# A change to a kernel

A Trainium2 kernel in raw Bass. Each change is traced through the code before it is run; then its result is given, and at the end why.

## The inputs

From the reference program:

~~~python
kernel_name = 'mk_conv_preact_d1_conv_nchw128_r4_0f927a'
~~~

The reference program's inputs, by name, type and shape:

~~~text
x: float32 [2, 32, 64, 64]
L0_conv_e0b0c1: float32 [32, 32, 3, 3]
L0_conv_e0b0c2: float32 [32, 32, 3, 3]
L0_conv_e0b1c1: float32 [32, 32, 3, 3]
L0_conv_e0b1c2: float32 [32, 32, 3, 3]
L0_conv_e1b0c1: float32 [32, 32, 3, 3]
L0_conv_e1b0c2: float32 [32, 32, 3, 3]
L0_conv_e1b0ds: float32 [32, 32, 1, 1]
L0_conv_e1b1c1: float32 [32, 32, 3, 3]
L0_conv_e1b1c2: float32 [32, 32, 3, 3]
L0_conv_e2b0c1: float32 [32, 32, 3, 3]
L0_conv_e2b0c2: float32 [32, 32, 3, 3]
L0_conv_e2b0ds: float32 [32, 32, 1, 1]
L0_conv_e2b1c1: float32 [32, 32, 3, 3]
L0_conv_e2b1c2: float32 [32, 32, 3, 3]
L0_conv_dec0w: float32 [32, 32, 2, 2]
L0_conv_dec1w: float32 [32, 32, 2, 2]
~~~

## The kernel

This version passes the check below. Parts that the changes do not touch are left out, as marked.

~~~python
from contextlib import ExitStack
from concourse import mybir
F32 = mybir.dt.float32
F32R = mybir.dt.float32r
BF16 = mybir.dt.bfloat16
ACT = mybir.ActivationFunctionType
ALU = mybir.AluOpType
IMAGES, CH, SIDE = 2, 32, 64
P = 4 * CH
BLOCKS = [SIDE // 2, SIDE // 4, SIDE // 8]
FRONT = [2, 2, 1]
EVEN_ROWS = [f + b + 1 for f, b in zip(FRONT, BLOCKS)]
EVEN_COLS = [38, 22, 12]
ODD_ROWS = [b + 1 for b in BLOCKS]
ODD_COLS = [BLOCKS[0] + 1, BLOCKS[1] + 2, BLOCKS[2] + 2]
FLAT_PITCH = BLOCKS[0] + 1
FLAT = (BLOCKS[0] + 2) * FLAT_PITCH + 2
ODD0_PITCH = 36
BN_SCALE = float(1.0 / (1.0 + 0.001) ** 0.5)
GN_EPS = 1e-5
BANK = 512
BANKS = 8
STATS = 6
STATS_ROWS = [(0, 10), (10, 12), (22, 10)]
VALUES = STATS * len(STATS_ROWS)
NORM_ROWS = [(0, 12), (12, 20)]
WARM_UP = [18, 11]
FILL = 2
LEAD = 1
LAST_ORDER = [(0, 0), (1, 0), (2, 0), (0, 1), (1, 1), (3, 0), (2, 1), (3, 1), (4, 0), (5, 0), (6, 0), (4, 1), (5, 1),
              (7, 0), (6, 1), (7, 1)]
RAW_SLOTS = 4
RELU_SLOTS = 4
WEIGHTS = [
# ... lines 35 to 41 left out
STAGE_NAMES = [w[0] for w in WEIGHTS if not w[0].endswith("ds")]
STAGE = {name: s for s, name in enumerate(STAGE_NAMES)}
W_INDEX = {name: k for k, (name, _, _) in enumerate(WEIGHTS)}
WHOLE = [(1, 1), (1, 2), (2, 1), (2, 2), (0, 0)]
SIDES = [(0, 0, 2 * CH, 2 * CH, (0, 1)), (0, 2 * CH, 2 * CH, 2 * CH, (0, 2)),
         (1, 0, CH, CH, (1, 0)), (1, CH, 3 * CH, CH, (1, 0)),
         (1, 2 * CH, CH, CH, (2, 0)), (1, 3 * CH, 3 * CH, CH, (2, 0))]
SIDES_BY_ACT = {(1, 0): 2, (1, 1): 2, (2, 0): 3, (2, 1): 2}
class Stage:
    def __init__(self, name, kind, level, rows, residual=None, shortcut=None):
        self.name, self.kind, self.level, self.rows = name, kind, level, rows
        self.residual, self.shortcut = residual, shortcut
        self.together = level == 2 or kind in ("dec0", "dec1")
        self.direct = level > 0
        self.from_bank = self.direct and kind == "even"
        if kind in ("dec0", "dec1"):
            self.total = 2 if kind == "dec0" else 8
            return
        self.total = ODD_ROWS[level] if kind in ("odd", "down") else BLOCKS[level]
STAGES = [
# ... lines 62 to 76 left out
SPLIT_ROWS = 2 * ODD_ROWS[1] + 1
SPLIT_COLS = 20
RELU_WIDTH = STAGES[0].rows * ODD_COLS[0] + 1
class Piece:
    def __init__(self, stage, index, images, row, rows):
        self.stage, self.index, self.images, self.row, self.rows = stage, index, images, row, rows
def cut_pieces():
    pieces = []
    for s, stage in enumerate(STAGES):
        for images in [range(IMAGES)] if stage.together else [range(i, i + 1) for i in range(IMAGES)]:
            for row in range(0, stage.total, stage.rows):
                pieces.append(Piece(s, len(pieces), images, row, min(stage.rows, stage.total - row)))
    return pieces
PIECES = cut_pieces()
def last_piece(stage, images, last_row):
    return max(p.index for p in PIECES if p.stage == stage and p.images[0] <= images[-1]
               and images[0] <= p.images[-1] and p.row <= last_row)
def last_row_read(piece):
    stage = STAGES[piece.stage]
    end = piece.row + piece.rows - 1
    if stage.kind == "odd":
        return min(end, BLOCKS[stage.level] - 1)
    if stage.kind == "down":
        return min(2 * end, BLOCKS[stage.level - 1] - 1)
    if stage.kind == "even":
        return end + 1
    return BLOCKS[2] - 1 if stage.kind == "dec0" else piece.row // 4
def build(nc, x, consts, weights, out):
    ctx = ExitStack()
    with ctx:
        def sb(name, shape, dt=F32):
            return ctx.enter_context(nc.sbuf_tensor(name, shape, dt))
        def sem(name):
            return ctx.enter_context(nc.semaphore(name))
# ... lines 111 to 116 left out
        split0 = sb("split0", [P, 2, IMAGES, 2, SPLIT_ROWS, SPLIT_COLS], F32R)
        even = [None] + [sb(f"even{v}", [P, 2, IMAGES, EVEN_ROWS[v], EVEN_COLS[v]], F32R) for v in (1, 2)]
# ... lines 119 to 131 left out
        corner = [corner1, corner2[:]]
# ... lines 133 to 148 left out
        psum = ctx.enter_context(nc.psum_tensor("psum", [P, BANKS, BANK], F32))
        const_loaded = sem("const_loaded")
        eye_loaded = sem("eye_loaded")
        x_loaded = [[sem(f"x_loaded{i}_{h}") for h in range(len(STATS_ROWS))] for i in range(IMAGES)]
        w_loaded = [sem(f"w_loaded_{n}") for n, _, _ in WEIGHTS]
        zeros_set = sem("zeros_set")
# ... lines 155 to 169 left out
        w_lo_first = sem("w_lo_first")
        w_lo = sem("w_lo")
        summed = sem("summed")
        relu_ready = sem("relu_ready")
        hi_ready = sem("hi_ready")
        lo_ready = sem("lo_ready")
        lo_kept = sem("lo_kept")
        hi_direct = sem("hi_direct")
        lo_direct = sem("lo_direct")
        up_lo_second = sem("up_lo_second")
        sides_by_act = sem("sides_by_act")
        sides_by_dve = sem("sides_by_dve")
        corner_ready = sem("corner_ready")
        skip1_ready = sem("skip1_ready")
        skip0_scaled = sem("skip0_scaled")
        skip0_added = sem("skip0_added")
        skip0_ready = sem("skip0_ready")
        result_ready = sem("result_ready")
        stored = sem("stored")
        def wait_w_lo(engine, k):
            if k == 0:
                engine.wait_ge(w_lo_first, 2)
            else:
                engine.wait_ge(w_lo, k)
        def even_inside(level, half, images, row, rows):
            f, b = FRONT[level], BLOCKS[level]
            at = even[level][:, half, images[0]:images[-1] + 1, f + row:f + row + rows, f:f + b]
            return at if len(images) > 1 else at[:, 0]
        def flat_inside(half, images, row, rows):
            start = (row + 1) * FLAT_PITCH + 1
            lines = flat0[:, half, images[0], start:start + rows * FLAT_PITCH]
            return lines.rearrange("p (r c) -> p r c", c=FLAT_PITCH)[:, :, 0:BLOCKS[0]]
        def split_inside(half, image, row, rows):
            return split0[:, half, image, :, row + 2:row + 2 + rows, 1:1 + BLOCKS[1]]
        def made_by(piece, half):
            stage = STAGES[piece.stage]
            if piece is DEC0[1] and half:
                return up_lo_second
            if stage.direct:
                return lo_direct if half else hi_direct
            if half == 0:
                return hi_ready
            return lo_ready if stage.residual is None else lo_kept
        def wait_half(engine, index, half):
            signal = made_by(PIECES[index], half)
            engine.wait_ge(signal, sum(made_by(p, half) is signal for p in PIECES[:index + 1]))
        def wait_relu(engine, index):
            if STAGES[PIECES[index].stage].from_bank:
                wait_half(engine, index, 1)
            else:
                engine.wait_ge(relu_ready, sum(not STAGES[p.stage].from_bank for p in PIECES[:index + 1]))
        def bank_of(piece):
            return psum[:, piece.index % BANKS, :]
        def blocks_in(flat, piece):
            stage = STAGES[piece.stage]
            cols = ODD_COLS[stage.level] if stage.kind in ("odd", "down") else BLOCKS[stage.level]
            count = len(piece.images)
            if count == 1:
                return flat[:, 0:piece.rows * cols].rearrange("p (r c) -> p r c", c=cols)
            return flat[:, 0:count * piece.rows * cols].rearrange("p (i r c) -> p i r c", i=count, c=cols)
        def fp32_of(piece):
            if STAGES[piece.stage].kind == "dec0":
                return relu[:, piece.index % RELU_SLOTS, 0:256]
            if STAGES[piece.stage].residual is not None:
                return block0[:, piece.images[0], piece.row:piece.row + piece.rows, :]
            return blocks_in(relu[:, piece.index % RELU_SLOTS, :], piece)
        def split_of(piece, half):
            stage = STAGES[piece.stage]
            if stage.kind == "dec0":
                return up[:, half, piece.row]
            if stage.kind in ("odd", "down"):
                at = odd[stage.level][:, half, piece.images[0]:piece.images[-1] + 1,
                                      piece.row:piece.row + piece.rows, :]
                return at if len(piece.images) > 1 else at[:, 0]
            if stage.name == "e0b0c2":
                return flat_inside(half, piece.images, piece.row, piece.rows)
            if stage.name == "e0b1c2":
                return split_inside(half, piece.images[0], piece.row, piece.rows)
            return even_inside(stage.level, half, piece.images, piece.row, piece.rows)
        def up_lo(engine, piece, signal):
            wait_relu(engine, piece.index)
            wait_half(engine, piece.index, 0)
            engine.tensor_tensor(split_of(piece, 1), fp32_of(piece), split_of(piece, 0).bitcast(F32),
                                 ALU.subtract).then_inc(signal, 1)
        def side_copy(level, image, copy):
            side, to, start, count, (sy, sx) = copy
            f = FRONT[level - 1] - 2
            if level == 1:
                source = split0[start:start + count, :, image, sx % 2, sy:sy + 2 * ODD_ROWS[1] - 1:2,
                                sx // 2:sx // 2 + ODD_COLS[1]]
            else:
                source = even[level - 1][start:start + count, :, image, f + sy:f + sy + 2 * ODD_ROWS[level] - 1:2,
                                         f + sx:f + sx + 2 * ODD_COLS[level] - 1:2]
            return sides[level][to:to + count, side, :, image], source.bitcast(F32)
        def source_of_level(level, image):
            return last_piece(STAGE["e0b1c2" if level == 1 else "e1b1c2"], [image], BLOCKS[level - 1] - 1)
        LEVEL0 = [p for p in PIECES if STAGES[p.stage].level == 0 and STAGES[p.stage].kind != "dec1"]
        LAST = [p for p in PIECES if STAGES[p.stage].kind == "dec1"]
        DEC0 = [p for p in PIECES if STAGES[p.stage].kind == "dec0"]
        spare = result[:].rearrange("p n c -> p (n c)")
        scaled = spare[:, 0:4 * P].rearrange("p (m c) -> p m c", m=4)
        eye = spare[:, 4 * P:5 * P]
        spread = spare[:, 5 * P:5 * P + IMAGES * 4 * VALUES].rearrange("p (i q s) -> p i q s", i=IMAGES, q=4)
        block = ctx.enter_context(nc.Block())
        @block.sync
        def _(sp):
            def load_x(image):
                for n, (row, rows) in enumerate(STATS_ROWS):
                    sp.dma_start(x_sb[:, image, row:row + rows, :],
                                 x[:, image, row:row + rows, :]).then_inc(x_loaded[image][n], 16)
            load_x(0)
            sp.dma_start(same_channel[:], consts[:, 0:P + 4]).then_inc(const_loaded, 16)
            for k, (name, products, _) in enumerate(WEIGHTS):
                if k >= RAW_SLOTS:
                    wait_w_lo(sp, k - RAW_SLOTS)
                sp.dma_start(raw[:, k % RAW_SLOTS, 0:products, :], weights[k][:]).then_inc(w_loaded[k], 16)
                if k == 0:
                    load_x(1)
                if k == 1:
                    sp.dma_start(eye, consts[:, P + 4:]).then_inc(eye_loaded, 16)
            stores = [(0, 1), (1, 1), (2, 2), (4, 2), (6, 2)]
            for first, count in stores:
                sp.wait_ge(result_ready, first + count)
                sp.dma_start(out[:, first:first + count], result[:, first:first + count]).then_inc(stored, 16)
            sp.wait_ge(stored, 16 * len(stores))
        @block.gpsimd
        def _(pool):
            first = FLAT_PITCH + 1
            every = flat0.bitcast(F32).rearrange("p h i n -> p (h i) n")
            pool.memset(every[:, :, 0:first], 0.0)
            pool.memset(every[:, :, BLOCKS[0] * FLAT_PITCH + first - 1:], 0.0)
            pool.memset(every[:, :, first - 1 + FLAT_PITCH:BLOCKS[0] * FLAT_PITCH + 1:FLAT_PITCH],
                        0.0).then_inc(zeros_set, 1)
            planes = split0[:].bitcast(F32).rearrange("p h i b r c -> p (h i b) r c")
            pool.memset(planes[:, :, 0:2, :], 0.0)
            pool.memset(planes[:, :, 2 + BLOCKS[0]:, :], 0.0)
            pool.memset(planes[:, :, 2:2 + BLOCKS[0], 0:1], 0.0)
            pool.memset(planes[:, :, 2:2 + BLOCKS[0], 1 + BLOCKS[1]:], 0.0).then_inc(zeros_set, 1)
            for v in (1, 2):
                f, b = FRONT[v], BLOCKS[v]
                maps = even[v][:].bitcast(F32).rearrange("p h i r c -> p (h i) r c")
                pool.memset(maps[:, :, 0:f, :], 0.0)
                pool.memset(maps[:, :, f + b:, :], 0.0)
                pool.memset(maps[:, :, f:f + b, 0:f], 0.0)
                pool.memset(maps[:, :, f:f + b, f + b:], 0.0).then_inc(zeros_set, 1)
            pool.wait_ge(w_scaled, 1)
            pool.wait_ge(w_hi, 1)
            for half in range(2):
                at = slice(2 * half, 2 * half + 2)
                pool.tensor_tensor(w_sb[0][:, 1, at], scaled[:, at], w_sb[0][:, 0, at].bitcast(F32),
                                   ALU.subtract).then_inc(w_lo_first, 1)
            for image in range(IMAGES):
                row, rows = NORM_ROWS[1]
                pool.wait_ge(norm_ready, (image + 1) * len(NORM_ROWS))
                pool.wait_ge(norm_hi, image + 1)
                pool.tensor_tensor(flat_inside(1, [image], row, rows), normed[:, image, row:row + rows, :],
                                   flat_inside(0, [image], row, rows).bitcast(F32),
                                   ALU.subtract).then_inc(norm_lo, 1)
            for piece in LEVEL0:
                if STAGES[piece.stage].residual is None:
                    wait_half(pool, piece.index, 0)
                    pool.tensor_tensor(split_of(piece, 1), fp32_of(piece), split_of(piece, 0).bitcast(F32),
                                       ALU.subtract).then_inc(lo_ready, 1)
            for image in range(IMAGES):
                wait_half(pool, last_piece(STAGE["e1b0c1"], [image], 0), 1)
                pool.wait_ge(skip0_scaled, image + 1)
                pool.tensor_tensor(normed[:, image], normed[:, image], x_sb[:, image], ALU.add).then_inc(skip0_added, 1)
            wait_half(pool, source_of_level(2, IMAGES - 1), 1)
            for q in range(4):
                i, j = q // 2, q % 2
                hi, lo = [even_inside(1, half, range(IMAGES), 0, BLOCKS[1])[:, :, i::2, j::2].bitcast(F32)
                          for half in range(2)]
                last = pool.tensor_tensor(skip1[:, i, :, j], hi, lo, ALU.add)
            last.then_inc(skip1_ready, 1)
            up_lo(pool, DEC0[1], up_lo_second)
        @block.scalar
        def _(act):
            def weights_hi(k):
                _, products, scale = WEIGHTS[k]
                act.wait_ge(w_loaded[k], 16)
                act.activation(w_sb[k][:, 0], raw[:, k % RAW_SLOTS, 0:products, :], ACT.Copy,
                               scale=scale).then_inc(w_hi, 1)
            def gather_corners(level, image, quadrants=range(4)):
                f, b = FRONT[level - 1], BLOCKS[level - 1]
                for q in quadrants:
                    i, j = q // 2, q % 2
                    if level == 1:
                        source = split0[0:CH, :, image, j, 2 + i:2 + b:2, 1:1 + BLOCKS[1]]
                    else:
                        source = even[level - 1][0:CH, :, image, f + i:f + b:2, f + j:f + b:2]
                    target = corner[level - 1][CH * q:CH * q + CH, :, image]
                    last = act.activation(target, source.bitcast(F32), ACT.Copy)
                if quadrants[-1] == 3:
                    last.then_inc(corner_ready, 1)
            def gather_sides(level, image):
                wait_half(act, source_of_level(level, image), 1)
                for copy in SIDES[:SIDES_BY_ACT[level, image]]:
                    target, source = side_copy(level, image, copy)
                    last = act.activation(target, source, ACT.Copy)
                last.then_inc(sides_by_act, 1)
            act.wait_ge(ground_set, 1)
            act.activation(scratch[:, 0, 7:8], eps4[:, 0:1], ACT.Sqrt)
            weights_hi(0)
            for image in range(IMAGES):
                act.wait_ge(moments_ready, image + 1)
                act.activation(scratch[:, image, 0:1], moments[:, image, 1:2], ACT.Sqrt,
                               bias=eps4[:, 0:1], scale=4.0).then_inc(deviation, 1)
                if image == 0:
                    act.activation(scaled, raw[:, 0, 0:4, :], ACT.Copy, scale=BN_SCALE).then_inc(w_scaled, 1)
                act.wait_ge(scale_ready, image + 1)
                if image == 0:
                    act.wait_ge(zeros_set, 1)
                row, rows = NORM_ROWS[1]
                act.activation(flat_inside(0, [image], row, rows), x_sb[:, image, row:row + rows, :],
                               ACT.Identity, bias=scratch[:, image, 6:7],
                               scale=scratch[:, image, 5:6]).then_inc(norm_hi, 1)
            act.wait_ge(eye_loaded, 16)
            act.activation(eye_r[:], eye, ACT.Copy).then_inc(eye_ready, 1)
            for piece in LEVEL0:
                wait_relu(act, piece.index)
                whole = fp32_of(piece)
                if STAGES[piece.stage].name == "e0b1c2":
                    whole = whole.rearrange("p r (c b) -> p b r c", b=2)
                act.activation(split_of(piece, 0), whole, ACT.Relu).then_inc(hi_ready, 1)
                if piece.index + 1 < len(WEIGHTS):
                    weights_hi(piece.index + 1)
                if piece is LEVEL0[-3]:
                    gather_sides(1, 0)
                if piece is LEVEL0[-2]:
                    gather_corners(1, 0, range(0, 2))
            def scale_skip0(image):
                act.activation(normed[:, image], block0[:, image], ACT.Relu, scale=BN_SCALE).then_inc(skip0_scaled, 1)
            scale_skip0(0)
            gather_sides(1, 1)
            gather_corners(1, 0, range(2, 4))
            gather_corners(1, 1)
            scale_skip0(1)
            for image in range(IMAGES):
                gather_sides(2, image)
                gather_corners(2, image)
            for image in range(IMAGES):
                act.wait_ge(skip0_added, image + 1)
                for q in range(4):
                    for i in range(2):
                        row = 2 * i + q // 2
                        source = normed[:, image, row::4, q % 2::2].rearrange("p a (b j) -> p a j b", j=2)
                        target = skip0[:, 4 * i + q, image].rearrange("p j a b -> p a j b")
                        last = act.activation(target, source, ACT.Copy)
                last.then_inc(skip0_ready, 1)
        @block.vector
        def _(dve):
            steps = [0]
            def step(instruction):
                steps[0] += 1
                instruction.then_inc(norm_step, 1)
                dve.wait_ge(norm_step, steps[0])
            def weights_lo(k):
                _, products, scale = WEIGHTS[k]
                dve.wait_ge(w_hi, k + 1)
                dve.scalar_tensor_tensor(out=w_sb[k][:, 1], in0=raw[:, k % RAW_SLOTS, 0:products, :], scalar=scale,
                                         in1=w_sb[k][:, 0].bitcast(F32), op0=ALU.mult,
                                         op1=ALU.subtract).then_inc(w_lo, 1)
            def norm(image):
                for n, (row, rows) in enumerate(STATS_ROWS):
                    dve.wait_ge(x_loaded[image][n], 16)
                    last = dve.bn_stats(stats[:, image, STATS * n:STATS * (n + 1)], x_sb[:, image, row:row + rows, :])
# ... lines 436 to 458 left out
                for n, (row, rows) in enumerate(NORM_ROWS):
                    dve.tensor_scalar(normed[:, image, row:row + rows, :], x_sb[:, image, row:row + rows, :], mean,
                                      s[:, 5:6], ALU.subtract, ALU.mult).then_inc(norm_ready, 1)
                    if n == 0:
                        dve.wait_ge(norm_ready, image * len(NORM_ROWS) + 1)
                        dve.wait_ge(norm_hi_first, image + 1)
                        dve.tensor_tensor(flat_inside(1, [image], row, rows), normed[:, image, row:row + rows, :],
# ... lines 466 to 469 left out
            def masks(levels):
# ... lines 471 to 484 left out
                step(last)
            def side_copies(level, image, first, count):
                for copy in SIDES[first:first + count]:
                    last = dve.tensor_copy(*side_copy(level, image, copy))
                if first + count == len(SIDES):
                    last.then_inc(sides_by_dve, 1)
            masks([0])
            norm(0)
            norm(1)
            masks([1, 2])
            for piece in PIECES[:DEC0[0].index]:
                stage = STAGES[piece.stage]
                image, rows = piece.images[0], slice(piece.row, piece.row + piece.rows)
                dve.wait_ge(summed, piece.index + 1)
                sums = blocks_in(bank_of(piece), piece)
                if stage.residual is None and not stage.from_bank and piece.index >= RELU_SLOTS:
# ... lines 501 to 504 left out
                for target, signal in ([(split_of(piece, 0), hi_direct)] if stage.direct else []) + \
# ... lines 506 to 514 left out
                    else:
                        last = dve.tensor_scalar(target, sums, 0.0, None, ALU.max)
                    last.then_inc(signal, 1)
                if 0 < piece.index < len(WEIGHTS):
                    weights_lo(piece.index)
# ... lines 520 to 522 left out
                if stage.direct:
                    if not stage.from_bank:
                        wait_relu(dve, piece.index)
                    wait_half(dve, piece.index, 0)
                    lo, hi = split_of(piece, 1), split_of(piece, 0).bitcast(F32)
                    if stage.from_bank:
                        for one in range(len(piece.images)) if len(piece.images) > 1 else [slice(None)]:
                            last = dve.scalar_tensor_tensor(out=lo[:, one], in0=sums[:, one], scalar=0.0,
                                                            in1=hi[:, one], op0=ALU.max, op1=ALU.subtract)
                        last.then_inc(lo_direct, 1)
                    else:
                        dve.tensor_tensor(lo, fp32_of(piece), hi, ALU.subtract).then_inc(lo_direct, 1)
                elif stage.residual is not None:
                    wait_half(dve, piece.index, 0)
                    if stage.name == "e0b1c2":
                        for parity in range(2):
                            last = dve.scalar_tensor_tensor(
                                out=split_of(piece, 1)[:, parity], in0=fp32_of(piece)[:, :, parity::2],
                                scalar=0.0, in1=split_of(piece, 0)[:, parity].bitcast(F32), op0=ALU.max,
                                op1=ALU.subtract)
                        last.then_inc(lo_kept, 1)
                    else:
                        dve.scalar_tensor_tensor(out=split_of(piece, 1), in0=fp32_of(piece), scalar=0.0,
                                                 in1=split_of(piece, 0).bitcast(F32), op0=ALU.max,
                                                 op1=ALU.subtract).then_inc(lo_kept, 1)
                if piece is LEVEL0[-2]:
                    side_copies(1, 0, 4, 2)
                elif piece.index in (source_of_level(level, image) for level in (1, 2)) and piece is not LEVEL0[-3]:
                    wait_half(dve, piece.index, 1)
                    first = SIDES_BY_ACT[stage.level + 1, image]
                    side_copies(stage.level + 1, image, first, len(SIDES) - first)
            for piece in DEC0:
                dve.wait_ge(summed, piece.index + 1)
                dve.wait_ge(skip1_ready, 1)
                wait_half(dve, piece.index - RELU_SLOTS, 1)
                for target, signal in [(split_of(piece, 0), hi_direct), (fp32_of(piece), relu_ready)]:
                    dve.scalar_tensor_tensor(out=target, in0=bank_of(piece)[:, 0:256], scalar=0.0,
                                             in1=skip1[:, piece.row].rearrange("p i j a b -> p (i j a b)"),
                                             op0=ALU.max, op1=ALU.add).then_inc(signal, 1)
                if piece.row == 0:
                    up_lo(dve, piece, lo_direct)
            dve.wait_ge(skip0_ready, IMAGES)
            for piece in LAST:
                dve.wait_ge(summed, piece.index + 1)
                dve.scalar_tensor_tensor(out=result[:, piece.row], in0=bank_of(piece)[:, 0:256], scalar=0.0,
                                         in1=skip0[:, piece.row].rearrange("p i j a b -> p (i j a b)"),
                                         op0=ALU.max, op1=ALU.add).then_inc(result_ready, 1)
        @block.tensor
        def _(pe):
            def products(target, terms, first=True, final=True):
                for n, (w, moving) in enumerate(terms):
                    last = pe.matmul(target, w, moving, start=(first and n == 0),
                                     stop=(final and n == len(terms) - 1))
                return last
            def wait_source(piece, half):
                last = last_row_read(piece)
                if piece.stage == 0:
                    second = last >= NORM_ROWS[1][0]
                    pe.wait_ge(norm_lo_first if half else norm_hi_first, piece.images[0] + 1)
                    if second:
                        pe.wait_ge(norm_lo if half else norm_hi, piece.images[0] + 1)
                else:
                    wait_half(pe, last_piece(piece.stage - 1, piece.images, last), half)
            def sum_stats(image):
                pe.wait_ge(stats_spread, image + 1)
                pe.matmul(psum[:, BANKS - 1, 0:4 * VALUES], same_channel[:, 0:P],
                          spread[:, image].rearrange("p q s -> p (q s)"),
                          start=True, stop=True).then_inc(stats_summed, 1)
            def warm_up(count, bank=BANKS - 2):
                for _ in range(count):
                    pe.matmul(psum[:, bank, 0:256], zeros[:, 0:P], zeros[:, 0:256], start=True, stop=True)
            pe.wait_ge(ground_set, 1)
            warm_up(WARM_UP[0])
# ... lines 596 to 598 left out
            for piece in PIECES[:DEC0[0].index]:
# ... lines 600 to 606 left out
                if piece.stage == STAGE["e1b0c1"]:
                    pe.wait_ge(zeros_set, 4)
                target = blocks_in(bank_of(piece), piece)
                flat_columns = piece.rows * FLAT_PITCH + piece.rows * FLAT_PITCH % 2
                if stage.kind == "odd" and level == 0:
                    target = bank_of(piece)[:, 0:flat_columns]
                terms = []
                if stage.shortcut == "identity":
                    if piece.row == 0 and level == 1:
                        pe.wait_ge(eye_ready, 1)
                    terms = [(eye_r[:], even_inside(level, half, images, piece.row, piece.rows)) for half in range(2)]
                elif stage.shortcut is not None:
                    wait_w_lo(pe, W_INDEX[stage.shortcut])
                    pe.wait_ge(corner_ready, (level - 1) * IMAGES + images[-1] + 1)
                    ds = w_sb[W_INDEX[stage.shortcut]]
                    hi, lo = [corner[level - 1][:, half, at] for half in range(2)]
                    if len(images) == 1:
                        hi, lo = hi[:, 0], lo[:, 0]
                    terms = [(ds[:, 0, 0], hi), (ds[:, 1, 0], hi), (ds[:, 0, 0], lo)]
                started = len(terms) > 0
                if started:
                    products(target, terms, final=False)
                if stage.kind == "even":
                    source, origin, stride, shifts, cols = odd[level], 0, 1, 2, BLOCKS[level]
                elif stage.kind == "odd":
                    source, origin, stride, shifts, cols = even[level], FRONT[level] - 1, 1, 2, ODD_COLS[level]
                else:
                    source, origin, stride, shifts, cols = even[level - 1], FRONT[level - 1] - 2, 2, 3, ODD_COLS[level]
                def moving(half, s):
                    if stage.name == "e1b0c1":
                        sy, sx = s // shifts, s % shifts
                        return split0[:, half, images[0], sx % 2, sy:sy + 2 * ODD_ROWS[1] - 1:2,
                                      sx // 2:sx // 2 + ODD_COLS[1]]
                    if stage.kind == "odd" and level == 0:
                        start = (piece.row + s // shifts) * FLAT_PITCH + s % shifts
                        return flat0[:, half, images[0], start:start + flat_columns]
                    r = origin + stride * piece.row + s // shifts
                    c = origin + s % shifts
                    blocks = source[:, half, at, r:r + stride * (piece.rows - 1) + 1:stride,
                                    c:c + stride * (cols - 1) + 1:stride]
                    return blocks if len(images) > 1 else blocks[:, 0]
                pe.wait_ge(w_hi, k + 1)
                if level == 2:
                    wait_relu(pe, piece.index + 1 - BANKS)
                    warm_up(FILL, (piece.index + 1) % BANKS)
                if stage.kind == "down":
                    wait_source(piece, 0)
                    wait_w_lo(pe, k)
                    whole = [[moving(half, shifts * sy + sx) for sy, sx in WHOLE] for half in range(2)]
                    products(target, [(w[:, part, n], m) for part in range(2) for n, m in enumerate(whole[0])],
                             final=False)
                    wait_source(piece, 1)
                    products(target, [(w[:, 0, n], m) for n, m in enumerate(whole[1])], first=False, final=False)
                    pe.wait_ge(sides_by_act, (level - 1) * IMAGES + images[-1] + 1)
                    pe.wait_ge(sides_by_dve, (level - 1) * IMAGES + images[-1] + 1)
                    terms = []
                    for side in range(2):
                        hi, lo = [sides[level][:, side, half, at] for half in range(2)]
                        if len(images) == 1:
                            hi, lo = hi[:, 0], lo[:, 0]
                        n = len(WHOLE) + side
                        terms += [(w[:, 0, n], hi), (w[:, 1, n], hi), (w[:, 0, n], lo)]
                    products(target, terms, first=False).then_inc(summed, 1)
                    continue
                wait_source(piece, 0)
                products(target, [(w[:, 0, s], moving(0, s)) for s in range(shifts ** 2)],
                         first=not started, final=False)
                if piece.index == 0:
                    pe.wait_ge(w_lo_first, 1)
                    products(target, [(w[:, 1, s], moving(0, s)) for s in range(2)], first=False, final=False)
                    pe.wait_ge(w_lo_first, 2)
                    products(target, [(w[:, 1, s], moving(0, s)) for s in range(2, 4)], first=False, final=False)
                else:
                    wait_w_lo(pe, k)
                    products(target, [(w[:, 1, s], moving(0, s)) for s in range(shifts ** 2)],
                             first=False, final=False)
                if piece.index == 1:
                    sum_stats(1)
                wait_source(piece, 1)
                products(target, [(w[:, 0, s], moving(1, s)) for s in range(shifts ** 2)],
                         first=False).then_inc(summed, 1)
            w = w_sb[W_INDEX["dec0w"]]
            hi, lo = [even_inside(2, half, range(IMAGES), 0, BLOCKS[2]) for half in range(2)]
            groups = [(piece, j) for piece in DEC0 for j in range(2)]
            def dec0_target(piece, j):
                return bank_of(piece)[:, 0:256].rearrange("p (i j a b) -> p i j a b", i=IMAGES, j=2, a=8)[:, :, j]
            wait_w_lo(pe, W_INDEX["dec0w"])
            wait_relu(pe, DEC0[0].index - BANKS)
            warm_up(FILL, DEC0[0].index % BANKS)
            wait_source(DEC0[0], 0)
            for n in range(len(groups) + LEAD):
                if n < len(groups):
                    piece, j = groups[n]
                    q = 2 * piece.row + j
                    if j == 0:
                        wait_relu(pe, piece.index - BANKS)
                    pe.matmul(dec0_target(piece, j), w[:, 0, q], hi, start=(j == 0), stop=False,
                              skip_group_check=True)
                    pe.matmul(dec0_target(piece, j), w[:, 1, q], hi, start=False, stop=False,
                              skip_group_check=True)
                if n >= LEAD:
                    piece, j = groups[n - LEAD]
                    if n == LEAD:
                        wait_source(piece, 1)
                    last = pe.matmul(dec0_target(piece, j), w[:, 0, 2 * piece.row + j], lo, start=False, stop=(j == 1),
                                     skip_group_check=True)
                    if j == 1:
                        last.then_inc(summed, 1)
            w = w_sb[W_INDEX["dec1w"]]
            wait_w_lo(pe, W_INDEX["dec1w"])
            wait_relu(pe, LAST[0].index - BANKS)
            warm_up(FILL, LAST[0].index % BANKS)
            for n, half in LAST_ORDER:
# ... lines 720 to 725 left out
                else:
                    products(bank_of(piece)[:, 0:256], [(w[:, 0, q], source)], first=False).then_inc(summed, 1)
def blocks_of(image_map):
    n, c, h, w = image_map.shape
    return image_map.reshape(n, c, h // 2, 2, w // 2, 2).transpose(3, 5, 1, 0, 2, 4).reshape(4 * c, n, h // 2, w // 2)
def conv_blocks(w, stride):
    import numpy as np
    shifts = stride + 1
    packed = np.zeros((2, 2, w.shape[1], shifts, shifts, 2, 2, w.shape[0]), w.dtype)
    for i, s, o in np.ndindex(2, shifts, 2):
        dy = 2 * s + i - stride * o - (stride - 1)
        for j, t, p in np.ndindex(2, shifts, 2):
            dx = 2 * t + j - stride * p - (stride - 1)
            if 0 <= dy < 3 and 0 <= dx < 3:
                packed[i, j, :, s, t, o, p, :] = w[:, :, dy, dx].T
    return packed.reshape(4 * w.shape[1], shifts * shifts, 4 * w.shape[0])
def pack_sides(packed):
    import numpy as np
    whole = [packed[:, 3 * sy + sx] for sy, sx in WHOLE]
    pairs = np.zeros((P, 2, P), packed.dtype)
    for side, to, start, count, (sy, sx) in SIDES:
        pairs[to:to + count, side] = packed[start:start + count, 3 * sy + sx]
    return np.concatenate([np.stack(whole, 1), pairs], 1)
def shortcut_blocks(w):
    import numpy as np
    packed = np.zeros((4, w.shape[1], 1, 4, w.shape[0]), w.dtype)
    for q in range(4):
        packed[q, :, 0, q, :] = w[:, :, 0, 0].T
    return packed.reshape(4 * w.shape[1], 1, 4 * w.shape[0])
def deconv_blocks(w):
    import numpy as np
    packed = np.zeros((4, w.shape[0], 4, 4 * w.shape[1]), w.dtype)
    for q in range(4):
        packed[q, :, q, :] = w.transpose(0, 2, 3, 1).reshape(w.shape[0], -1)
    return packed.reshape(4 * w.shape[0], 4, 4 * w.shape[1])
def kernel(**inputs):
# ... lines 762 to 765 left out
    part = np.arange(P)
# ... lines 767 to 783 left out
    ap = {n: nc.dram_tensor(n, a.shape, F32, kind="ExternalInput").ap() for n, a in arrays.items()}
    out = nc.dram_tensor("out", (P, 8, IMAGES * 2 * 64), F32, kind="ExternalOutput").ap()
# ... lines 786 to 790 left out
~~~

## The check

Each version is built for the chip and then run in the instruction-level simulator with its race detector on. The run must end, and the outputs must be finite and agree with the reference within bounds. A version can fail by a data race, a semaphore race, a deadlock, NaN or inf, wrong values, a read of memory that it has not written, or a refusal by the build. The simulator fills memory that was never written with NaN and refuses most reads of bytes that still belong to an earlier tile. The race detector takes semaphore waits and drains, with what follows from them, as order. Queue order serves between TensorE's matmuls and transposes, except in the row-tile case below; on another engine it does not order a compute instruction's write after an earlier compute instruction's read, whatever the distance. It also counts as data races, when nothing orders them, two engines on one PSUM bank and 32-partition quadrant, reads included; two matmuls from different row tiles of one tiling mode into one bank and quadrant; and two Pool instructions in which different Q7 cores both read or both write the same 16 partitions, the cores being counted from each operand's start partition. A wait on an engine's compute instruction covers its earlier compute instructions. Most reads of SBUF or PSUM bytes last written under another tensor's name are refused, padding included.

## Change 1, to the kernel above

~~~diff
--- before.py
+++ after.py
@@ -176,7 +176,9 @@
         lo_kept = sem("lo_kept")
         hi_direct = sem("hi_direct")
         lo_direct = sem("lo_direct")
+        up_hi_second = sem("up_hi_second")
         up_lo_second = sem("up_lo_second")
+        corner_by_dve = sem("corner_by_dve")
         sides_by_act = sem("sides_by_act")
         sides_by_dve = sem("sides_by_dve")
         corner_ready = sem("corner_ready")
@@ -203,8 +205,8 @@
             return split0[:, half, image, :, row + 2:row + 2 + rows, 1:1 + BLOCKS[1]]
         def made_by(piece, half):
             stage = STAGES[piece.stage]
-            if piece is DEC0[1] and half:
-                return up_lo_second
+            if piece is DEC0[1]:
+                return up_lo_second if half else up_hi_second
             if stage.direct:
                 return lo_direct if half else hi_direct
             if half == 0:
@@ -261,6 +263,13 @@
                 source = even[level - 1][start:start + count, :, image, f + sy:f + sy + 2 * ODD_ROWS[level] - 1:2,
                                          f + sx:f + sx + 2 * ODD_COLS[level] - 1:2]
             return sides[level][to:to + count, side, :, image], source.bitcast(F32)
+        def corner_copy(level, image, q):
+            f, b, i, j = FRONT[level - 1], BLOCKS[level - 1], q // 2, q % 2
+            if level == 1:
+                source = split0[0:CH, :, image, j, 2 + i:2 + b:2, 1:1 + BLOCKS[1]]
+            else:
+                source = even[level - 1][0:CH, :, image, f + i:f + b:2, f + j:f + b:2]
+            return corner[level - 1][CH * q:CH * q + CH, :, image], source.bitcast(F32)
         def source_of_level(level, image):
             return last_piece(STAGE["e0b1c2" if level == 1 else "e1b1c2"], [image], BLOCKS[level - 1] - 1)
         LEVEL0 = [p for p in PIECES if STAGES[p.stage].level == 0 and STAGES[p.stage].kind != "dec1"]
@@ -335,6 +344,7 @@
                 pool.wait_ge(skip0_scaled, image + 1)
                 pool.tensor_tensor(normed[:, image], normed[:, image], x_sb[:, image], ALU.add).then_inc(skip0_added, 1)
             wait_half(pool, source_of_level(2, IMAGES - 1), 1)
+            pool.wait_ge(sides_by_dve, 2 * IMAGES)
             for q in range(4):
                 i, j = q // 2, q % 2
                 hi, lo = [even_inside(1, half, range(IMAGES), 0, BLOCKS[1])[:, :, i::2, j::2].bitcast(F32)
@@ -350,15 +360,8 @@
                 act.activation(w_sb[k][:, 0], raw[:, k % RAW_SLOTS, 0:products, :], ACT.Copy,
                                scale=scale).then_inc(w_hi, 1)
             def gather_corners(level, image, quadrants=range(4)):
-                f, b = FRONT[level - 1], BLOCKS[level - 1]
                 for q in quadrants:
-                    i, j = q // 2, q % 2
-                    if level == 1:
-                        source = split0[0:CH, :, image, j, 2 + i:2 + b:2, 1:1 + BLOCKS[1]]
-                    else:
-                        source = even[level - 1][0:CH, :, image, f + i:f + b:2, f + j:f + b:2]
-                    target = corner[level - 1][CH * q:CH * q + CH, :, image]
-                    last = act.activation(target, source.bitcast(F32), ACT.Copy)
+                    last = act.activation(*corner_copy(level, image, q), ACT.Copy)
                 if quadrants[-1] == 3:
                     last.then_inc(corner_ready, 1)
             def gather_sides(level, image):
@@ -404,9 +407,10 @@
             gather_corners(1, 0, range(2, 4))
             gather_corners(1, 1)
             scale_skip0(1)
-            for image in range(IMAGES):
-                gather_sides(2, image)
-                gather_corners(2, image)
+            gather_sides(2, 0)
+            gather_corners(2, 0)
+            gather_sides(2, 1)
+            gather_corners(2, 1, range(3, 4))
             for image in range(IMAGES):
                 act.wait_ge(skip0_added, image + 1)
                 for q in range(4):
@@ -416,6 +420,8 @@
                         target = skip0[:, 4 * i + q, image].rearrange("p j a b -> p a j b")
                         last = act.activation(target, source, ACT.Copy)
                 last.then_inc(skip0_ready, 1)
+            wait_relu(act, DEC0[1].index)
+            act.activation(split_of(DEC0[1], 0), fp32_of(DEC0[1]), ACT.Copy).then_inc(up_hi_second, 1)
         @block.vector
         def _(dve):
             steps = [0]
@@ -551,11 +557,15 @@
                     wait_half(dve, piece.index, 1)
                     first = SIDES_BY_ACT[stage.level + 1, image]
                     side_copies(stage.level + 1, image, first, len(SIDES) - first)
+                    if stage.level == 1 and image == 1:
+                        for q in range(3):
+                            last = dve.tensor_copy(*corner_copy(2, 1, q))
+                        last.then_inc(corner_by_dve, 1)
             for piece in DEC0:
                 dve.wait_ge(summed, piece.index + 1)
                 dve.wait_ge(skip1_ready, 1)
                 wait_half(dve, piece.index - RELU_SLOTS, 1)
-                for target, signal in [(split_of(piece, 0), hi_direct), (fp32_of(piece), relu_ready)]:
+                for target, signal in [(split_of(piece, 0), hi_direct), (fp32_of(piece), relu_ready)][piece.row:]:
                     dve.scalar_tensor_tensor(out=target, in0=bank_of(piece)[:, 0:256], scalar=0.0,
                                              in1=skip1[:, piece.row].rearrange("p i j a b -> p (i j a b)"),
                                              op0=ALU.max, op1=ALU.add).then_inc(signal, 1)
@@ -569,10 +579,10 @@
                                          op0=ALU.max, op1=ALU.add).then_inc(result_ready, 1)
         @block.tensor
         def _(pe):
-            def products(target, terms, first=True, final=True):
+            def products(target, terms, first=True, final=True, skip=False):
                 for n, (w, moving) in enumerate(terms):
                     last = pe.matmul(target, w, moving, start=(first and n == 0),
-                                     stop=(final and n == len(terms) - 1))
+                                     stop=(final and n == len(terms) - 1), skip_group_check=skip)
                 return last
             def wait_source(piece, half):
                 last = last_row_read(piece)
@@ -617,13 +627,20 @@
                     terms = [(eye_r[:], even_inside(level, half, images, piece.row, piece.rows)) for half in range(2)]
                 elif stage.shortcut is not None:
                     wait_w_lo(pe, W_INDEX[stage.shortcut])
-                    pe.wait_ge(corner_ready, (level - 1) * IMAGES + images[-1] + 1)
+                    if level == 1:
+                        corners = (corner_ready, images[0] + 1)
+                    else:
+                        pe.wait_ge(corner_by_dve, 1)
+                        corners = (corner_ready, 2 * IMAGES)
                     ds = w_sb[W_INDEX[stage.shortcut]]
                     hi, lo = [corner[level - 1][:, half, at] for half in range(2)]
                     if len(images) == 1:
                         hi, lo = hi[:, 0], lo[:, 0]
                     terms = [(ds[:, 0, 0], hi), (ds[:, 1, 0], hi), (ds[:, 0, 0], lo)]
-                started = len(terms) > 0
+                    if level == 2:
+                        pe.wait_ge(*corners)
+                shortcut_last = stage.shortcut is not None and stage.shortcut != "identity" and level == 1
+                started = len(terms) > 0 and not shortcut_last
                 if started:
                     products(target, terms, final=False)
                 if stage.kind == "even":
@@ -646,17 +663,28 @@
                                     c:c + stride * (cols - 1) + 1:stride]
                     return blocks if len(images) > 1 else blocks[:, 0]
                 pe.wait_ge(w_hi, k + 1)
-                if level == 2:
+                if level == 2 and stage.kind != "down":
                     wait_relu(pe, piece.index + 1 - BANKS)
                     warm_up(FILL, (piece.index + 1) % BANKS)
                 if stage.kind == "down":
-                    wait_source(piece, 0)
-                    wait_w_lo(pe, k)
                     whole = [[moving(half, shifts * sy + sx) for sy, sx in WHOLE] for half in range(2)]
-                    products(target, [(w[:, part, n], m) for part in range(2) for n, m in enumerate(whole[0])],
-                             final=False)
+                    if level == 2:
+                        for image in images:
+                            wait_half(pe, source_of_level(2, image), 0)
+                            for n, m in enumerate(whole[0]):
+                                pe.matmul(target[:, image], w[:, 0, n], m[:, image], start=(image == 0 and n == 0),
+                                          stop=False, skip_group_check=True)
+                        wait_w_lo(pe, k)
+                        products(target, [(w[:, 1, n], m) for n, m in enumerate(whole[0])], first=False, final=False,
+                                 skip=True)
+                    else:
+                        wait_source(piece, 0)
+                        wait_w_lo(pe, k)
+                        products(target, [(w[:, part, n], m) for part in range(2) for n, m in enumerate(whole[0])],
+                                 final=False)
                     wait_source(piece, 1)
-                    products(target, [(w[:, 0, n], m) for n, m in enumerate(whole[1])], first=False, final=False)
+                    products(target, [(w[:, 0, n], m) for n, m in enumerate(whole[1])], first=False, final=False,
+                             skip=level == 2)
                     pe.wait_ge(sides_by_act, (level - 1) * IMAGES + images[-1] + 1)
                     pe.wait_ge(sides_by_dve, (level - 1) * IMAGES + images[-1] + 1)
                     terms = []
@@ -666,7 +694,7 @@
                             hi, lo = hi[:, 0], lo[:, 0]
                         n = len(WHOLE) + side
                         terms += [(w[:, 0, n], hi), (w[:, 1, n], hi), (w[:, 0, n], lo)]
-                    products(target, terms, first=False).then_inc(summed, 1)
+                    products(target, terms, first=False, skip=level == 2).then_inc(summed, 1)
                     continue
                 wait_source(piece, 0)
                 products(target, [(w[:, 0, s], moving(0, s)) for s in range(shifts ** 2)],
@@ -683,8 +711,12 @@
                 if piece.index == 1:
                     sum_stats(1)
                 wait_source(piece, 1)
-                products(target, [(w[:, 0, s], moving(1, s)) for s in range(shifts ** 2)],
-                         first=False).then_inc(summed, 1)
+                last = products(target, [(w[:, 0, s], moving(1, s)) for s in range(shifts ** 2)],
+                                first=False, final=not shortcut_last)
+                if shortcut_last:
+                    pe.wait_ge(*corners)
+                    last = products(target, terms, first=False)
+                last.then_inc(summed, 1)
             w = w_sb[W_INDEX["dec0w"]]
             hi, lo = [even_inside(2, half, range(IMAGES), 0, BLOCKS[2]) for half in range(2)]
             groups = [(piece, j) for piece in DEC0 for j in range(2)]
~~~

### Trace

1. The diff, hunk by hunk.
- New semaphores `up_hi_second`, `corner_by_dve`.
- `made_by`: half 0 of `DEC0[1]` moves from `hi_direct` to `up_hi_second`.
- `corner_copy` is factored out of `gather_corners` with the same slices.
- Pool gains `wait_ge(sides_by_dve, 4)` before the `skip1` adds.
- ACT gathers only quadrant 3 of `corner[1]` for image 1, and at its end copies the relu slot of `DEC0[1]` into `up[:, 0, 1]`.
- DVE copies quadrants 0 to 2 of that corner, then `corner_by_dve`; `[piece.row:]` drops its hi write for row 1.
- PE: `skip` flag; the level-1 shortcut moves to the end of its group; level 2 waits on `corner_by_dve`.
- PE, level-2 down piece: `wait_relu(pe, piece.index + 1 - BANKS)` and `warm_up` dropped, first matmuls split per image.

2. `DEC0[1]` counts. `total = 2` and `up[:, half, piece.row]` give rows 0 and 1; `STAGES` is left out. DVE still increments `relu_ready` for row 1. ACT's `wait_relu` counts non-`from_bank` pieces, `dec0` among them, and that count is unchanged. `hi_direct` loses only its last increment, and `wait_half` counts through `made_by`, so a wait on `DEC0[1]` half 0 becomes `up_hi_second >= 1`. Pool's `up_lo` waits for `relu_ready` and that signal before reading `up[:, 0, 1]`. The choice of PE wait in the `LAST` loop is left out; `wait_source` would follow `made_by`. ACT already writes float32r by Copy into `eye_r` and `w_sb`, SBUF to SBUF. A cycle? DVE's `DEC0[1]` write needs `summed` and `skip1_ready`; ACT's `skip0_ready` increments precede its new wait, so DVE's `wait_ge(skip0_ready, 2)` is met.

3. Pool's new wait. `sides_by_dve` rises when `first + count == 6`: at `LEVEL0[-2]` (1), `LEVEL0[-1]` (2), and the last `e1b1c2` piece of each image (3, 4). Those copies wait only on DVE's own `lo_direct`, nothing from `skip1`. The value 4 is reached, and DVE needs `skip1_ready` only later.

4. Corners. `corner_ready` rises when `quadrants[-1] == 3`: (1,0) second call gives 1, (1,1) gives 2, (2,0) gives 3, (2,1) with `range(3, 4)` gives 4, equal to `2 * IMAGES`. At level 1 `images[0] + 1` gives 1 and 2, as before for single images. DVE's condition `stage.level == 1 and image == 1` inside the `elif` holds once, at `source_of_level(2, 1)`: `LEVEL0[-1]` has level 0. The copies follow `wait_half(dve, piece.index, 1)`; the lo write itself waited on hi, so both halves of `even[1]` are complete. Each copy is single-input, reading 32 partitions from 0 and writing from 0, 32 or 64, as the side copies on DVE cross quadrants from SBUF to SBUF. ACT writes partitions 96 to 127 and image 0: disjoint bytes. PE waits on both signals before the reads.

5. Does `corner2` reuse bytes that need a write-after-read order? Its declaration is left out, and `corner1` is a view of something unseen. DVE has waited on `summed` for the last `e1b1c2` piece, which covers every earlier PE read, and ACT's level-2 gathers stood behind the same piece through `lo_direct`. The moved write carries at least the PE order of the old one.

6. Level-1 shortcut last. `started` is False, so `products(..., first=not started)` opens the group with the first hi product; the shortcut terms accumulate with `first=False`, the last has `stop`, and `summed` hangs on it. `terms` survives for a stage of kind `even`; only the `down` branch reassigns it and then does `continue`. `warm_up` at level 2 targets bank `index + 1`, not the open group.

7. Per-image matmuls into the down piece D. Target is `[P, 2, 5, 10]`, 100 columns: image 0 columns 0 to 49, image 1 columns 50 to 99. The first matmul has `start` and writes 128 partitions. The Trainium skill, "PSUM — Partial Sum Buffer", states that it clears the written-bits of the whole bank on those quadrants, and that a later matmul without the flag overwrites where the bit is clear. Image 1's first matmul therefore overwrites, and the remaining ones add. Values are the same sum. `w_hi >= k + 1` still precedes; `wait_w_lo` precedes part 1. If D carried a shortcut, the new `start` would discard it, but the passing code also opened D with `first=True`, so D has none.

8. The removed wait. `wait_relu(pe, D + 1 - 8)` covered DVE's reads of piece D−7 and, by covering earlier DVE instructions, of D−8, whose bank D overwrites. Is D's first matmul still after those reads? Lines 600 to 606 are left out and may hold a bank wait. The printed lines decide it anyway: DVE handles pieces in index order, and level 1 runs four stages of per-image pieces. D's first matmul waits on `hi_direct` of `source_of_level(2, 0)`, the last image-0 piece of `e1b1c2`. `moving` for `e1b0c1` takes all 17 rows, so level-1 pieces are whole maps (17×18 = 306, 16×16 = 256 columns), and that piece is D−2. Piece D−1 had PE wait on its own source, D−3. All DVE reads of D−8 precede those instructions, so the bank is free. With two `e1b1c2` pieces per image the wait would be on D−3, still after D−8.

9. Bank conflicts around D. PE writes bank D%8 while DVE reads banks (D−2)%8 and (D−1)%8: different banks. Image 0's matmuls read `even[1]` image 0, hi half, while DVE writes its lo half and image 1: disjoint bytes. The border zeros of `even[1]` fall under `zeros_set >= 4` at `e1b0c1`. Image 1 waits on D−1's hi. Part-1 products over both images come after both waits.

10. The next piece. D+1 uses bank (D−7)%8; it is level 2 and not `down`, so it still runs `wait_relu(pe, D + 2 - 8)` before its warm-up and main products, which covers D−7. A shortcut matmul issued before that wait follows D's `wait_source(piece, 1)` on D−1's lo. The dropped `warm_up` wrote only zeros that the next `start` overwrote; nothing reads them.

11. `stop`/`start` checks. D's group is opened on a partial target, and every matmul into it carries `skip_group_check=True` (`skip=level == 2` on all three `products` calls). For other calls `skip_group_check=False` is passed explicitly, the ordinary checked form.

12. Weighing. No printed line shows an unordered access, an unmet wait or a changed sum. The riskiest new access is D's first matmul into bank D%8 without the dropped `wait_relu`; `wait_half(pe, source_of_level(2, image), 0)` closes it. Residual risk lies in left-out lines: the aliasing of `corner2`, and the `LAST` loop's waits. The forecast is a pass.

Verdict before the run: it passes the check (chance of passing: 80 in 100).

### Result

The version passed the check. It also gave the right result on a Trainium2 chip.

## Why change 1 passed

A near version failed with a data race:

~~~text
RaceCondition: Serialization hazard (Pool instruction with Q7 core 2 writing SBUF partitions 32-47 then Pool instruction with Q7 core 0 writing SBUF partitions 32-47): the earlier instruction is Pool instruction #38 and engine Pool is only synchronized with Pool instructions through #36 when the current instruction issues; two Q7 cores both reading, or both writing, the same 16 SBUF partitions at the same time can corrupt data and hang the Pool engine (seen on trn2 hardware). Make the Pool engine wait for the earlier instruction's completion before it issues the current one.
Earlier instruction:
[cut]
~~~

From that version to this one (the hunks that bear on the fault; 5 others are left out):

~~~diff
--- before.py
+++ after.py
@@ -344,8 +344,4 @@
                 pool.wait_ge(skip0_scaled, image + 1)
                 pool.tensor_tensor(normed[:, image], normed[:, image], x_sb[:, image], ALU.add).then_inc(skip0_added, 1)
-            wait_half(pool, source_of_level(2, 0), 1)
-            for q in range(4):
-                last = pool.tensor_copy(*corner_copy(2, 0, q))
-            last.then_inc(corner_by_pool, 1)
             wait_half(pool, source_of_level(2, IMAGES - 1), 1)
             pool.wait_ge(sides_by_dve, 2 * IMAGES)
@@ -412,7 +408,8 @@
             gather_corners(1, 1)
             scale_skip0(1)
-            for image in range(IMAGES):
-                gather_sides(2, image)
-            gather_corners(2, 1)
+            gather_sides(2, 0)
+            gather_corners(2, 0)
+            gather_sides(2, 1)
+            gather_corners(2, 1, range(3, 4))
             for image in range(IMAGES):
                 act.wait_ge(skip0_added, image + 1)
@@ -561,4 +558,8 @@
                     first = SIDES_BY_ACT[stage.level + 1, image]
                     side_copies(stage.level + 1, image, first, len(SIDES) - first)
+                    if stage.level == 1 and image == 1:
+                        for q in range(3):
+                            last = dve.tensor_copy(*corner_copy(2, 1, q))
+                        last.then_inc(corner_by_dve, 1)
             for piece in DEC0:
                 dve.wait_ge(summed, piece.index + 1)
@@ -630,6 +631,6 @@
                         corners = (corner_ready, images[0] + 1)
                     else:
-                        pe.wait_ge(corner_by_pool, 1)
-                        corners = (corner_ready, IMAGES + 1)
+                        pe.wait_ge(corner_by_dve, 1)
+                        corners = (corner_ready, 2 * IMAGES)
                     ds = w_sb[W_INDEX[stage.shortcut]]
                     hi, lo = [corner[level - 1][:, half, at] for half in range(2)]
~~~

The most fragile part is the level-2 corner gather. `corner_copy` reads partitions `0:CH` and writes `CH * q:CH * q + CH`, so for `q = 1` the target starts at partition 32. The rule comes from the message: two Q7 cores must not write the same 16 partitions without a wait between them. Cores are counted from the operand's start partition.

The near version ran `pool.tensor_copy(*corner_copy(2, 0, q))`. At `q = 1`, core 0 writes partitions 32-47. Instruction #38, with core 2 on 32-47, starts at partition 0. It is likely the last `normed` add that increments `skip0_added`; the message is cut. If so, the only wait between them, `wait_half(pool, source_of_level(2, 0), 1)`, is on DVE's `lo_direct`, and Pool was synchronized only through #36. The Trainium skill, "GPSIMD Engine Reference", states that consecutive Pool instructions form no barrier between cores. The hazard is real on trn2.

This version gives the copies to ACT (`gather_corners(2, 0)`, `gather_corners(2, 1, range(3, 4))`) and to `dve.tensor_copy(*corner_copy(2, 1, q))`. Every printed Pool instruction then spans all partitions from 0, so each core keeps its own 16. The DVE copies follow `wait_half(dve, piece.index, 1)`. PE reads the corners after `pe.wait_ge(corner_by_dve, 1)` and `corner_ready` reaching `2 * IMAGES`, which is 4.

The trace in hindsight. The forecast was right; steps 4 and 8 decided it.

- Step 3, "wait only on DVE's own `lo_direct`": the `LEVEL0[-1]` copies wait on `lo_kept`, and DVE also waits on `summed` for each piece.
- Step 7, "`[P, 2, 5, 10]`, 100 columns": `ODD_ROWS[2]` is 9, giving `[P, 2, 9, 10]`, 180 columns, 0-89 and 90-179.
- Step 11, "`skip=level == 2` on all three": the first call has `skip=True`.
- Step 10, "zeros that the next `start` overwrote": `warm_up` wrote columns `0:256`, and a level-2 target has at most 180 columns, so only part was overwritten; the rest is not read.

Step 8 (four whole-map level-1 stages) and step 2 (dtype of `eye_r`) rested on left-out lines. The race-detector pass settles the doubts on `corner2` aliasing, the `LAST` waits and the bank of the down piece. The chip run separately gave the right result.

To carry over. When a copy whose target starts at another partition than 0 is moved between engines, check whether it lands on Pool. There, count the Q7 cores from each operand's start partition, and look for a completion wait after any earlier Pool instruction in which another core reads or writes those 16 partitions the same way.
